# A change to a kernel

A Trainium2 kernel in raw Bass. Each change is traced through the code before it is run; then its result is given, and at the end why.

## The inputs

The reference program's inputs, by name, type and shape:

~~~text
x: float32 [4, 32, 128, 128]
L0_conv_filters: float32 [24, 2, 15, 15]
L0_conv_w1: float32 [32, 768]
L0_conv_b1: float32 [32]
L1_conv_weight: float32 [32, 32, 5, 5]
L2_conv_w1: float32 [32, 128]
L2_conv_b1: float32 [128]
L2_conv_w2: float32 [128, 288]
L2_conv_b2: float32 [288]
L3_conv_weights1: float32 [32, 32, 16, 16]
~~~

## The kernel

This version passes the check below. Parts that the changes do not touch are left out, as marked.

~~~python
import math
from contextlib import ExitStack
import numpy as np
import concourse.bass as bass
from concourse import mybir
from concourse.alu_op_type import AluOpType as ALU
F32 = mybir.dt.float32
F16 = mybir.dt.float16
ACT = mybir.ActivationFunctionType
AX = mybir.AxisListType
ABSMAX = bass.bass_isa.ReduceOp.absmax
B, C, H, W = 4, 32, 128, 128
P = 128
HR, WR = H // 2, W // 2
NPIX = HR * WR
SO = 24
KF = 15
M0 = 4 * SO
TINY = 1e-30
EPS = 1e-5
PADW = WR + 8
ROW = 2 * PADW
PROWS = HR + 7
IMG_RUN = HR * ROW
PLANE = PROWS * ROW + 8
QR = 16
QRUN = QR * ROW
NQ = HR // QR
NG = B * NQ
SLOTS = 4
CQ = C // SLOTS
CHUNK = 512
NCH = NPIX // CHUNK
K1 = 16
K2 = 9
PR1, PC1 = HR + 3, WR + 4
MODES = 16
AHEAD = 2 * SLOTS
BANKS = 4
TT = NPIX // P
def build(nc, xt, xn, fw, w1, lw, v1, v2, w3, w3n, const, basis, ibasis, out):
    es = ExitStack()
    with es:
        def sb(name, shape, dt=F32, stack=es):
            return stack.enter_context(nc.sbuf_tensor(name, shape, dt))
        def sem(name):
            return es.enter_context(nc.semaphore(name))
        X = sb("X", [P, B * NPIX])
# ... lines 49 to 60 left out
        shift = sb("shift", [P, B])
        fmax = sb("fmax", [P, SO])
        fall = sb("fall", [P, SO])
        frec = sb("frec", [P, SO])
        frow = sb("frow", [1, 4, SO])
        fcol = sb("fcol", [M0, 1])
        wmax = sb("wmax", [P, 2])
        wall = sb("wall", [P, 2])
        wrec = sb("wrec", [P, 2])
        wload = sb("wload", [P, C * P])
        mv3 = sb("mv3", [P, B, 2])
        zero16 = sb("zero16", [P, P], F16)
        zero32 = sb("zero32", [P, P])
        s0 = ExitStack()
        patch = sb("patch", [P, SLOTS, QR, 2, PADW], F16, s0)
        fws = sb("fws", [P, 4, M0], F32, s0)
        fwh = sb("fwh", [P, 4, M0], F16, s0)
        fwl = sb("fwl", [P, 4, M0], F16, s0)
        w1h = sb("w1h", [M0, C, P], F16, s0)
        w1l = sb("w1l", [M0, C, P], F16, s0)
        HL = sb("HL", [P, HR, 2, PADW], F16, s0)
        sq = sb("sq", [M0, 2, 2, CHUNK], F32, s0)
        power = sb("power", [M0, 2, CHUNK], F32, s0)
        mag = sb("mag", [M0, 2, CHUNK], F32, s0)
        mhl = sb("mhl", [M0, 4, 2, CHUNK], F16, s0)
        s0.close()
        s1 = ExitStack()
        xin = sb("xin", [P, 2, NPIX], F32, s1)
        t32 = sb("t32", [P, NPIX], F32, s1)
        PH = sb("PH", [P, 2, 2, PR1, PC1], F16, s1)
# ... lines 91 to 111 left out
        G = sb("G", [P, 2, B * C], F32, s3)
        XX = sb("XX", [P, 2, B, 2, C], F32, s3)
        WL = sb("WL", [P, 2, 2, C * C], F32, s3)
        WW = sb("WW", [P, 2, C, 2, C], F32, s3)
        prod = sb("prod", [P, 4, C, 2 * C], F32, s3)
        R = sb("R", [P, 2, B, C], F32, s3)
        LL = sb("LL", [P, 4, B, 4, C], F32, s3)
        s3.close()
        pc = es.enter_context(nc.psum_tensor("pc", [P, 4, CHUNK], F32))
        py = es.enter_context(nc.psum_tensor("py", [P, 2, CHUNK], F32))
        pn = es.enter_context(nc.psum_tensor("pn", [P, CHUNK], F32))
        pw = es.enter_context(nc.psum_tensor("pw", [P, CHUNK], F32))
        planes = nc.dram_tensor("planes", [P, 4, PLANE], F16)
        planes_ap = planes.ap()
        def cc(name):
            at, n = CONST_AT[name]
            return cst[:, at:at + n]
# ... lines 129 to 131 left out
        w1_in = sem("w1_in")
        lw_in = sem("lw_in")
        zeros_set = sem("zeros_set")
# ... lines 135 to 139 left out
        fcol_ready = sem("fcol_ready")
# ... lines 141 to 146 left out
        patch_in = [sem(f"patch_in{i}") for i in range(SLOTS)]
        conv_done = sem("conv_done")
        square_done = sem("square_done")
        power_done = sem("power_done")
        mag_done = sem("mag_done")
        maghl_done = sem("maghl_done")
        y_ready = sem("y_ready")
        group_stat = sem("group_stat")
        mag_hi = sem("mag_hi")
        filters_ready = sem("filters_ready")
        y_out = sem("y_out")
# ... lines 158 to 194 left out
        v_chain = sem("v_chain")
        p_chain = sem("p_chain")
        LASTJOB = 2 + 2 * B
        JOBS = [(1, b) for b in range(B)] + [(2, b) for b in range(B)]
        block = es.enter_context(nc.Block())
        @block.sync
        def _(sp):
            sp.dma_start(cst[:, :], const).then_inc(const_in, 16)
            sp.dma_start(fws[:, :, :].rearrange("p g m -> p (g m)"), fw).then_inc(fw_in, 16)
            for b in range(B):
                sp.dma_start(X[:, b * NPIX:(b + 1) * NPIX], xt[:, b * NPIX:(b + 1) * NPIX]).then_inc(xt_in[b], 16)
                if b == 0:
                    sp.dma_start(wload[0:M0, :], w1).then_inc(w1_in, 16)
            sp.wait_ge(zeros_set, 1)
            for pr in range(2):
                for pcol in range(2):
# ... lines 211 to 217 left out
            sp.wait_ge(w1_split, 1)
            sp.dma_start(wload[:, 0:K1 * P], lw).then_inc(lw_in, 16)
            for b in range(B):
                sp.wait_ge(planes_out, (b + 1) * 64)
                with sp.Fori(0, NQ) as q:
                    with sp.Fori(0, CQ) as cq:
                        for s in range(SLOTS):
                            sp.wait_ge(conv_done, q * (2 * C) + cq * (2 * SLOTS)
                                       + (b * (2 * NQ * C) + 2 * (s - SLOTS + 1) + AHEAD))
                            for plane in range(4):
                                src = bass.AP(planes, cq * (SLOTS * 4 * PLANE) + q * QRUN
                                              + ((b * C + s) * 4 * PLANE + plane * PLANE),
                                              [[ROW, 8], [1, 4], [1, QRUN]])
                                dst = patch[32 * plane:32 * plane + 32, s, :, :, :].rearrange("p r h w -> p (r h w)")
                                sp.dma_start(dst, src).then_inc(patch_in[s], 16)
            sp.wait_ge(y_out, 1 + NG)
            for b in range(B):
                if b >= 2:
# ... lines 236 to 241 left out
            for kt in range(2):
                sp.dma_start(WL[:, kt, 0, :], w3[kt]).then_inc(w3_in, 16)
                sp.dma_start(WL[:, kt, 1, :], w3n[kt]).then_inc(w3_in, 16)
            for s in range(4):
                sp.dma_start(bas[:, s, :], basis[s]).then_inc(bas_in[s], 16)
# ... lines 247 to 262 left out
        def _(gp):
            steps = [0]
            def link(ins):
                steps[0] += 1
                ins.then_inc(p_chain, 1)
                gp.wait_ge(p_chain, steps[0])
            nc.gpsimd.memset(HL[:, :, :, :], 0.0).then_inc(zeros_set, 1)
            nc.gpsimd.memset(zero16[:, :], 0.0)
            nc.gpsimd.memset(wmax[:, :], 0.0)
            nc.gpsimd.memset(zero32[:, :], 0.0).then_inc(zeros_set, 1)
            gp.wait_ge(fmax_ready, 1)
            nc.gpsimd.partition_all_reduce(fall[:, :], fmax[:, :], P, ABSMAX).then_inc(fall_ready, 1)
            gp.wait_ge(wmax_ready, 1)
            nc.gpsimd.partition_all_reduce(wall[:, 0:1], wmax[:, 0:1], P, ABSMAX).then_inc(wall_ready, 1)
            for b in range(B):
                xb = X[:, b * NPIX:(b + 1) * NPIX]
                xb3 = xb.rearrange("p (r w) -> p r w", w=WR)
                hi = HL[:, :, 0, 4:4 + WR]
                lo = HL[:, :, 1, 4:4 + WR]
                if b == 0:
                    gp.wait_ge(staged, 1)
                    gp.wait_ge(zeros_out, 16 * 8)
                else:
                    link(nc.gpsimd.tensor_scalar(xb, xb, rstd[:, b:b + 1], shift[:, b:b + 1], ALU.mult, ALU.add))
                    gp.wait_ge(planes_out, 64 * b)
                    link(nc.gpsimd.tensor_copy(hi, xb3))
                    link(nc.gpsimd.tensor_tensor(lo, xb3, hi, ALU.subtract))
                for a in range(2):
                    for e in range(2):
                        plane = 2 * (1 - a) + (1 - e)
                        at = (3 + a) * ROW - (1 - e)
                        g = 2 * a + e
                        gp.dma_start(planes_ap[b * C:(b + 1) * C, plane, at:at + IMG_RUN],
                                     HL[32 * g:32 * g + 32, :, :, :].rearrange("p r h w -> p (r h w)")
                                     ).then_inc(planes_out, 16)
            gp.wait_ge(wmax_ready, 2)
            nc.gpsimd.partition_all_reduce(wall[:, 1:2], wmax[:, 1:2], P, ABSMAX).then_inc(wall_ready, 1)
            gp.wait_ge(y_out, 1 + NG)
            nc.gpsimd.memset(PH[:, :, :, :, :].rearrange("p k h r w -> p (k h r w)"), 0.0).then_inc(border_clear, 1)
            for b in range(B):
                gp.wait_ge(kmax_ready, b + 1)
                nc.gpsimd.partition_all_reduce(kall[:, :], kmax[:, :], P, ABSMAX).then_inc(kall_ready, 1)
            gp.wait_ge(w3_in, 64)
            for kt in range(2):
                a = WL[:, kt, 0, :].rearrange("p (o i) -> p o i", i=C)
                n = WL[:, kt, 1, :].rearrange("p (o i) -> p o i", i=C)
                link(nc.gpsimd.tensor_tensor(WW[:, kt, :, 0, :], a, n, ALU.add))
                link(nc.gpsimd.tensor_tensor(WW[:, kt, :, 1, :], a, n, ALU.subtract))
            nc.gpsimd.tensor_scalar(WW[:, :, :, :, :].rearrange("p k o t i -> p (k o t i)"),
                                    WW[:, :, :, :, :].rearrange("p k o t i -> p (k o t i)"),
                                    0.5, None, ALU.mult).then_inc(ww_ready, 1)
            gp.wait_ge(ww_ready, 1)
            gp.wait_ge(XX_ready, 2)
            for b in range(B):
                nc.gpsimd.tensor_tensor(
                    prod[:, b, :, :], WW[:, 1, :, :, :].rearrange("p o t i -> p o (t i)"),
                    XX[:, 1, b, :, :].rearrange("p t i -> p (t i)").unsqueeze(1).broadcast_to([P, C, 2 * C]),
                    ALU.mult).then_inc(prod_ready, 1)
        @block.scalar
        def _(act):
            def root(j, n):
                act.wait_ge(var_ready, j + 1)
                nc.scalar.activation(std[:, 0:n], var[:, 0:n], ACT.Sqrt).then_inc(std_ready, 1)
            root(0, B)
            def step(t, k, n=None):
                act.wait_ge(conv_done, t + (1 + AHEAD))
                nc.scalar.activation(sq[:, k % 2, :, :], pc[0:M0, 2 * (k % 2):2 * (k % 2) + 2, :],
                                     ACT.Square).then_inc(square_done, 1)
                act.wait_ge(power_done, t + 1)
                nc.scalar.activation(mag[:, k % 2, :], power[:, k % 2, :], ACT.Sqrt).then_inc(mag_done, 1)
            def group_out(g):
                act.wait_ge(y_ready, g + 1)
                nc.scalar.activation(X[:, bass.ds(g * (2 * CHUNK), 2 * CHUNK)],
                                     py[:, :, :].rearrange("p h n -> p (h n)"), ACT.Identity,
                                     bias=cc("b1"), scale=yscale[:, 0:1]).then_inc(y_out, 1)
            act.wait_ge(const_in, 16)
            act.wait_ge(w1_split, 1)
            step(0, 0)
            step(1, 1)
            with act.Fori(0, NG - 1) as g:
                with act.Fori(0, CQ) as cq:
                    for s in range(2 * SLOTS):
                        step(g * (2 * C) + cq * (2 * SLOTS) + (s + 2), s + 2)
                group_out(g)
            g = NG - 1
            with act.Fori(0, CQ - 1) as cq:
                for s in range(2 * SLOTS):
                    step(cq * (2 * SLOTS) + (g * 2 * C + s + 2), s + 2)
            for s in range(2 * SLOTS - 2):
                step((g * 2 * C) + (CQ - 1) * 2 * SLOTS + s + 2, s + 2)
            group_out(g)
            root(1, B)
            act.wait_ge(norm_ready, 1)
            for b in range(B):
                xb = X[:, b * NPIX:(b + 1) * NPIX]
                nc.scalar.activation(xb, xb, ACT.Identity, bias=shift[:, b:b + 1],
                                     scale=rstd[:, b:b + 1]).then_inc(in_done, 1)
            for k, (layer, b) in enumerate(JOBS):
                root(2 + k, 1)
                act.wait_ge(norm_ready, 2 + k)
                if k < 2:
                    act.wait_ge(border_clear, 1)
                else:
                    act.wait_ge(chunk_done, NCH * (k - 1))
                nc.scalar.activation(PH[:, k % 2, 0, 1:1 + HR, 1:1 + WR],
                                     X[:, b * NPIX:(b + 1) * NPIX].rearrange("p (r w) -> p r w", w=WR),
                                     ACT.Identity, bias=shift[:, 0:1], scale=rstd[:, 0:1]).then_inc(hi_done, 1)
            root(LASTJOB, B)
            with act.Fori(0, TT // 2) as t2:
                for s in range(2):
                    act.wait_ge(xT_done, 2 * t2 + (s + 1 + 2))
                    nc.scalar.activation(xT[:, s, :], py[:, s, :], ACT.Identity).then_inc(xT_out, 1)
        @block.vector
        def _(ve):
            steps = [0]
            def link(ins):
                steps[0] += 1
                ins.then_inc(v_chain, 1)
                ve.wait_ge(v_chain, steps[0])
            def batch_stats(b):
                for i in range(NCH):
                    last = nc.vector.bn_stats(bst[:, i, :], X[:, b * NPIX + i * CHUNK:b * NPIX + (i + 1) * CHUNK])
                link(last)
            def aggregate(to, n):
                for i in range(n):
                    last = nc.vector.bn_aggr(to[:, i, :], bst[:, i * NCH:(i + 1) * NCH, :].rearrange("p n s -> p (n s)"))
                link(last)
            def moments_of(mv, n):
                nc.vector.tensor_copy(mom[:, 0:n, 0], mv[:, 0:n, 0])
                link(nc.vector.tensor_tensor(mom[:, 0:n, 1], mv[:, 0:n, 0], mv[:, 0:n, 0], ALU.mult))
                nc.vector.tensor_tensor(mom[:, 0:n, 1], mom[:, 0:n, 1], mv[:, 0:n, 1], ALU.add).then_inc(moments, 1)
            def finish_norm(j, n, done=None):
                ve.wait_ge(group_sums, j + 1)
                link(nc.vector.tensor_copy(red[:, 0:n, :].rearrange("p n s -> p (n s)"), pn[:, 0:2 * n]))
                link(nc.vector.tensor_tensor(var[:, 0:n], red[:, 0:n, 0], red[:, 0:n, 0], ALU.mult))
                link(nc.vector.tensor_tensor(var[:, 0:n], red[:, 0:n, 1], var[:, 0:n], ALU.subtract))
                nc.vector.tensor_scalar(var[:, 0:n], var[:, 0:n], 0.0, EPS, ALU.max, ALU.add).then_inc(var_ready, 1)
                ve.wait_ge(std_ready, j + 1)
                link(nc.vector.reciprocal(rstd[:, 0:n], std[:, 0:n]))
# ... lines 402 to 408 left out
            nc.vector.tensor_reduce(fmax[:, :], fws[:, :, :].rearrange("p g (x s) -> p s (g x)", s=SO),
                                    AX.X, ALU.max, apply_absolute_value=True).then_inc(fmax_ready, 1)
            for b in range(B):
                ve.wait_ge(xt_in[b], 16)
# ... lines 413 to 418 left out
            ve.wait_ge(fall_ready, 1)
            link(nc.vector.tensor_scalar(fall[:, :], fall[:, :], TINY, None, ALU.max))
            link(nc.vector.reciprocal(frec[:, :], fall[:, :]))
            for i in range(4):
                last = nc.vector.tensor_copy(frow[0:1, i, :], fall[0:1, :])
            last.then_inc(frow_ready, 1)
            link(nc.vector.tensor_tensor(
                fws[:, :, :].rearrange("p g (x s) -> p (g x) s", s=SO),
                fws[:, :, :].rearrange("p g (x s) -> p (g x) s", s=SO),
                frec[:, :].unsqueeze(1).broadcast_to([P, 16, SO]), ALU.mult))
            link(nc.vector.tensor_copy(fwh[:, :, :], fws[:, :, :]))
# ... lines 430 to 434 left out
            ve.wait_ge(zeros_out, 16 * 8)
            link(nc.vector.tensor_copy(HL[:, :, 0, 4:4 + WR], xb3))
            nc.vector.tensor_tensor(HL[:, :, 1, 4:4 + WR], xb3, HL[:, :, 0, 4:4 + WR], ALU.subtract).then_inc(staged, 1)
            ve.wait_ge(fcol_ready, 1)
            link(nc.vector.tensor_copy(fcol[:, :], pw[0:M0, 0:1]))
            ve.wait_ge(w1_in, 16)
            ve.wait_ge(zeros_set, 2)
            link(nc.vector.tensor_scalar(wload[0:M0, :], wload[0:M0, :], fcol[:, 0:1], None, ALU.mult))
            nc.vector.tensor_reduce(wmax[0:M0, 0:1], wload[0:M0, :], AX.X, ALU.max,
                                    apply_absolute_value=True).then_inc(wmax_ready, 1)
            ve.wait_ge(wall_ready, 1)
            link(nc.vector.tensor_scalar(yscale[:, :], wall[:, 0:1], TINY, None, ALU.max))
            link(nc.vector.reciprocal(wrec[:, 0:1], yscale[:, :]))
            link(nc.vector.tensor_scalar(wload[0:M0, :], wload[0:M0, :], wrec[0:M0, 0:1], None, ALU.mult))
            flat_h = w1h[:, :, :].rearrange("p c m -> p (c m)")
            link(nc.vector.tensor_copy(flat_h, wload[0:M0, :]))
            nc.vector.tensor_tensor(w1l[:, :, :].rearrange("p c m -> p (c m)"), wload[0:M0, :], flat_h,
                                    ALU.subtract).then_inc(w1_split, 1)
            ve.wait_ge(lw_in, 16)
            wl = wload[:, 0:K1 * P]
            nc.vector.tensor_reduce(wmax[:, 1:2], wl, AX.X, ALU.max, apply_absolute_value=True).then_inc(wmax_ready, 1)
            def step(t, k):
                ve.wait_ge(square_done, t + 1)
                nc.vector.tensor_tensor(power[:, k % 2, :], sq[:, k % 2, 0, :], sq[:, k % 2, 1, :],
                                        ALU.add).then_inc(power_done, 1)
                ve.wait_ge(mag_done, t + 1)
                nc.vector.tensor_copy(mhl[:, k % 4, 0, :], mag[:, k % 2, :]).then_inc(mag_hi, 1)
                ve.wait_ge(mag_hi, t + 1)
                nc.vector.tensor_tensor(mhl[:, k % 4, 1, :], mag[:, k % 2, :], mhl[:, k % 4, 0, :],
                                        ALU.subtract).then_inc(maghl_done, 1)
            def group_stats(g):
                ve.wait_ge(y_out, g + 2)
                for i in range(2):
                    nc.vector.bn_stats(bst[:, bass.ds(g * 2 + i, 1), :].rearrange("p o s -> p (o s)"),
                                       X[:, bass.ds(g * (2 * CHUNK) + i * CHUNK, CHUNK)]).then_inc(group_stat, 1)
            step(0, 0)
            step(1, 1)
            with ve.Fori(0, NG - 1) as g:
                with ve.Fori(0, CQ) as cq:
                    for s in range(2 * SLOTS):
                        step(g * (2 * C) + cq * (2 * SLOTS) + (s + 2), s + 2)
                group_stats(g)
            g = NG - 1
            with ve.Fori(0, CQ - 1) as cq:
                for s in range(2 * SLOTS):
                    step(cq * (2 * SLOTS) + (g * 2 * C + s + 2), s + 2)
            for s in range(2 * SLOTS - 2):
                step((g * 2 * C) + (CQ - 1) * 2 * SLOTS + s + 2, s + 2)
            group_stats(g)
            ve.wait_ge(group_stat, 2 * NG)
            ve.wait_ge(wall_ready, 2)
            link(nc.vector.tensor_scalar(lscale[:, :], wall[:, 1:2], TINY, None, ALU.max))
            link(nc.vector.reciprocal(wrec[:, 1:2], lscale[:, :]))
            link(nc.vector.tensor_scalar(wl, wl, wrec[:, 1:2], None, ALU.mult))
# ... lines 489 to 500 left out
            def prepare(k):
# ... lines 502 to 510 left out
                if layer == 2:
                    nc.vector.tensor_scalar(pool[:, 0:1], pn[:, 2:3], rstd[:, 0:1], shift[:, 0:1],
                                            ALU.mult, ALU.add).then_inc(pool_ready, 1)
                    filters(k)
                if k < 2:
# ... lines 516 to 539 left out
                for g in range(4):
                    q = rows[32 * g:32 * g + 32]
                    nc.vector.tensor_copy(q[:, :, :, WR + 1], q[:, :, :, WR - g % 2])
                nc.vector.tensor_copy(rows[:, :, :, WR + 2], rows[:, :, :, 2]).then_inc(padded, 1)
            def filters(k):
                b = JOBS[k][1]
                if b == 0:
                    ve.wait_ge(v_in, 32)
                ve.wait_ge(hid_sum, b + 1)
                nc.vector.tensor_scalar(hid[:, :], pw[:, 8:9], cc("vb1"), 0.0, ALU.add, ALU.max).then_inc(hid_ready, 1)
                ve.wait_ge(k_sum, b + 1)
                link(nc.vector.tensor_tensor(k9[:, :], pw[:, 16:16 + K2], cc("vb2"), ALU.add))
                nc.vector.tensor_reduce(kmax[:, :], k9[:, :], AX.X, ALU.max,
                                        apply_absolute_value=True).then_inc(kmax_ready, 1)
                ve.wait_ge(kall_ready, b + 1)
                link(nc.vector.tensor_scalar(kscale[:, b:b + 1], kall[:, :], TINY, None, ALU.max))
# ... lines 556 to 570 left out
            def evict(k):
                layer, b = JOBS[k]
                scale = lscale[:, 0:1] if layer == 1 else kscale[:, b:b + 1]
                for n in range(NCH):
                    ve.wait_ge(chunk_done, NCH * k + n + 1)
                    xc = X[:, b * NPIX + n * CHUNK:b * NPIX + (n + 1) * CHUNK]
                    nc.vector.scalar_tensor_tensor(xc, pc[:, n % 4, :], scale, xc, ALU.mult,
                                                   ALU.add).then_inc(chunk_out, 1)
# ... lines 579 to 592 left out
            with ve.Fori(0, TT // 2) as t2:
                for s in range(2):
                    ve.wait_ge(xT_done, 2 * t2 + (s + 1))
                    for b in range(B):
                        last = nc.vector.tensor_scalar(xg[:, s, b, :], X[:, bass.ds(t2 * (2 * P) + (b * NPIX + s * P), P)],
                                                       rstd[:, b:b + 1], shift[:, b:b + 1], ALU.mult, ALU.add)
                    last.then_inc(xg_ready, 1)
            ve.wait_ge(spec_done, 1)
            cosw = cc("cosw").rearrange("p (k g) -> p k g", k=2)
# ... lines 602 to 634 left out
            for sgn in range(2):
                tab = sinw if sgn else cosw
                for kt in range(2):
                    for g in range(4):
                        last = nc.vector.tensor_scalar(LL[:, 2 * sgn + kt, :, g, :], R[:, kt, :, :],
                                                       tab[:, kt, g:g + 1], None, ALU.mult)
            last.then_inc(LL_ready, 1)
            for n in range(NCH):
                for b in range(B):
                    i = n * B + b
                    ve.wait_ge(inv_done, i + 1)
                    xc = X[:, b * NPIX + n * CHUNK:b * NPIX + (n + 1) * CHUNK]
                    nc.vector.tensor_tensor(xc, xc, pc[:, i % 4, :], ALU.add).then_inc(inv_out, 1)
        @block.tensor
        def _(pe):
            nc.tensor.sem_inc(conv_done, AHEAD)
            nc.tensor.sem_inc(chunk_out, BANKS)
            nc.tensor.sem_inc(y_out, 1)
            nc.tensor.sem_inc(xT_done, 2)
            def stats(j, n, pooled=False):
                pe.wait_ge(moments, j + 1)
                ins = nc.tensor.matmul(pn[:, 0:2 * n], cc("channel" if j == 1 else "group"),
                                       mom[:, 0:n, :].rearrange("p n s -> p (n s)"), start=True, stop=True)
                if pooled:
                    ins = nc.tensor.matmul(pn[:, 2:4], cc("channel"), mom[:, 0:1, :].rearrange("p n s -> p (n s)"),
                                           start=True, stop=True)
                ins.then_inc(group_sums, 1)
            pe.wait_ge(const_in, 16)
            stats(0, B)
            pe.wait_ge(frow_ready, 1)
            nc.tensor.matmul(pw[0:M0, 0:1], frow[0:1, :, :].rearrange("p g s -> p (g s)"), cc("one")[0:1, :],
                             start=True, stop=True).then_inc(fcol_ready, 1)
            pe.wait_ge(fw_split, 1)
            pe.wait_ge(w1_split, 1)
            pe.wait_ge(zeros_set, 2)
            def conv(k, quad, slot):
                half = k % 2
                if half == 0:
                    pe.wait_ge(patch_in[slot], quad * 64 + 64)
                for ri in range(2):
                    mm = 0
                    for kt in range(2):
                        for wt, h in ((fwh, 0), (fwh, 1), (fwl, 0)):
                            last = nc.tensor.matmul(
                                pc[0:M0, 2 * half + ri, :], wt[:, 2 * kt + ri, :],
                                patch[:, slot, 8 * half:8 * half + 8, h, 4 * kt:4 * kt + WR],
                                start=(mm == 0), stop=(mm == 5))
                            mm += 1
                last.then_inc(conv_done, 1)
            def mix(t, k, cq):
                pe.wait_ge(maghl_done, t + 1)
                c = cq * SLOTS + k // 2
                for wt, h in ((w1h, 0), (w1h, 1), (w1l, 0)):
                    lhs = wt[:, bass.ds(c, 1), :].rearrange("p o m -> p (o m)")
                    nc.tensor.matmul(py[:, k % 2, :], lhs, mhl[:, k % 4, h, :], start=False, stop=False)
            def zeros(to, start, stop):
                return nc.tensor.matmul(to, zero16[:, :], zero16[:, :].unsqueeze(1).broadcast_to([P, 4, P]),
                                        start=start, stop=stop)
            def step(g, cq, s, ahead=True):
                t = g * (2 * C) + cq * (2 * SLOTS) + s
                if ahead:
                    pe.wait_ge(square_done, t + 1)
                    co = (s + 2) // 2
                    conv(s + 2, g * CQ + cq + co // SLOTS, co % SLOTS)
                mix(t, s, cq)
            def open_sum(g):
                pe.wait_ge(y_out, g + 1)
                for h in range(2):
                    zeros(py[:, h, :], True, False)
            def close_sum():
                for h in range(2):
                    last = zeros(py[:, h, :], False, True)
                last.then_inc(y_ready, 1)
            conv(0, 0, 0)
            conv(1, 0, 0)
            with pe.Fori(0, NG - 1) as g:
                open_sum(g)
                with pe.Fori(0, CQ) as cq:
                    for s in range(2 * SLOTS):
                        step(g, cq, s)
                close_sum()
            g = NG - 1
            open_sum(g)
            with pe.Fori(0, CQ - 1) as cq:
                for s in range(2 * SLOTS):
                    step(g, cq, s)
            for s in range(2 * SLOTS):
                step(g, CQ - 1, s, ahead=s < 2 * SLOTS - 2)
            close_sum()
            stats(1, B)
            pe.wait_ge(lw_split, 1)
            def block_conv(k, half):
                layer, b = JOBS[k]
                side = 4 if layer == 1 else 3
# ... lines 729 to 732 left out
                with pe.Fori(0, BANKS) as i:
                    pe.wait_ge(chunk_out, i + (NCH * k + BANKS * half + 1))
                    mm, total = 0, 3 * side * side
                    for s in range(side * side):
# ... lines 737 to 741 left out
                        for wt, h in ((hi, 0), (hi, 1), (lo, 0)):
# ... lines 743 to 746 left out
                            mm += 1
                    last.then_inc(chunk_done, 1)
            def filter_net(k):
                b = JOBS[k][1]
                if b == 0:
                    pe.wait_ge(v_in, 32)
                pe.wait_ge(pool_ready, b + 1)
                nc.tensor.matmul(pw[:, 8:9], v1s[:, :], pool[0:C, 0:1], start=True, stop=True).then_inc(hid_sum, 1)
                pe.wait_ge(hid_ready, b + 1)
                for t in range(K2):
                    last = nc.tensor.matmul(pw[:, 16 + t:17 + t], v2s[:, t, :], hid[:, :], start=True, stop=True)
                last.then_inc(k_sum, 1)
            stats(2, 1)
            for k in range(2 * B):
# ... lines 761 to 770 left out
            def transposes(t, s):
                pe.wait_ge(xg_ready, t + 1)
                for b in range(B):
                    last = nc.tensor.transpose(py[:, s % 2, b * P:(b + 1) * P], xg[:, s % 2, b, :], cc("ident"))
                last.then_inc(xT_done, 1)
            def spectrum(t, s, t4):
                pe.wait_ge(xT_out, t + 1)
                pe.wait_ge(bas_in[s], t4 * 16 + 16)
                for m in range(4):
                    last = nc.tensor.matmul(pc[:, m, :], bas[:, s, m * P:(m + 1) * P], xT[:, s % 2, :],
                                            start=False, stop=False)
                last.then_inc(spec_tile, 1)
            transposes(0, 0)
            with pe.Fori(0, TT // 4 - 1) as t4:
# ... lines 785 to 792 left out
            for m in range(4):
                last = zeros(pc[:, m, :], False, True)
            last.then_inc(spec_done, 1)
            pe.wait_ge(G_ready, 2)
            perm = cc("mirror").rearrange("p (i o m) -> p i o m", i=2, o=2)
            for o in range(2):
                for i in range(2):
                    last = nc.tensor.matmul(pn[:, o * P:(o + 1) * P], perm[:, i, o, :], G[:, i, :],
                                            start=(i == 0), stop=(i == 1))
            last.then_inc(Gn_ready, 1)
            pe.wait_ge(LL_ready, 1)
            for n in range(NCH):
                pe.wait_ge(ibas_in[n % 2], 16 * (n // 2 + 1))
                for b in range(B):
# ... lines 807 to 809 left out
                    for m in range(4):
                        last = nc.tensor.matmul(pc[:, i % 4, :], LL[:, m, b, :, :].rearrange("p g o -> p (g o)"),
                                                ibas[:, n % 2, m, :], start=(m == 0), stop=(m == 3))
                    last.then_inc(inv_done, 1)
def _const_columns():
    widths = [("group", P), ("channel", P), ("ident", P), ("mirror", 4 * P), ("taps", K2 * 4 * K2), ("chan", C),
              ("cosw", 8), ("sinw", 8), ("one", 1), ("b1", 1), ("vb1", 1), ("vb2", K2)]
    at, where = 0, {}
    for name, n in widths:
        where[name] = (at, n)
        at += n
    return where, at
CONST_AT, CONST_COLS = _const_columns()
# ... lines 823 to 851 left out
def _bases():
    m = np.arange(MODES * MODES)
    pos = np.arange(NPIX)
    turns = (m[:, None] // MODES * (pos[None, :] // WR) + m[:, None] % MODES * (pos[None, :] % WR)) % HR
    angle = 2 * math.pi * turns / HR
    cas = np.stack([np.cos(angle) + np.sin(angle), np.cos(angle) - np.sin(angle)]).reshape(4, P, NPIX)
    basis = cas.reshape(4 * P, TT, P).transpose(1, 2, 0)
    ibasis = cas.reshape(4, P, NCH, CHUNK).transpose(2, 1, 0, 3).reshape(NCH, P, 4 * CHUNK)
    return np.ascontiguousarray(basis, np.float32), np.ascontiguousarray(ibasis, np.float32)
def _phases(v):
    v = v.reshape(B, C, HR, 2, WR, 2).transpose(3, 5, 1, 0, 2, 4)
    return np.ascontiguousarray(v).reshape(P, B * NPIX)
def _filters(f):
    out = np.zeros((P, 2, 2, 2, 2, SO), f.dtype)
    for p in range(P):
        i2, plane, j2 = p // 4 % 8, p // 32, p % 4
        i, j = 2 * i2 + plane // 2, 2 * j2 + plane % 2
        for kt in range(2):
            for a in range(2):
                for e in range(2):
                    dx, dy = i - a, 8 * kt + j - e
                    if 0 <= dx < KF and 0 <= dy < KF:
                        out[p, kt, :, a, e, :] = f[:, :, dy, dx].T
    return out.reshape(P, 4 * M0)
def _mix(w):
    out = np.zeros((4, SO, C, 4, C), w.dtype)
    for g in range(4):
        out[g, :, :, g, :] = w.reshape(C, C, SO).transpose(2, 1, 0)
    return out.reshape(M0, C * P)
def _blocks(w):
    out = np.zeros((2, 2, C, 4, 4, 2, 2, C), w.dtype)
    for a in range(2):
        for e in range(2):
            for sy in range(4):
                for sx in range(4):
                    for oa in range(2):
                        for oe in range(2):
                            i = 3 - (2 * (sy - 1) + a - oa)
                            j = 3 - (2 * (sx - 1) + e - oe)
                            if 0 <= i < 5 and 0 <= j < 5:
                                out[a, e, :, sy, sx, oa, oe, :] = w[:, :, i, j].T
    return out.reshape(P, K1 * P)
def _modes(w):
    n = np.roll(np.flip(w, (-2, -1)), (1, 1), (-2, -1))
    return [np.ascontiguousarray(v.transpose(2, 3, 1, 0)).reshape(2, P, C * C) for v in (w, n)]
def kernel(x, L0_conv_filters, L0_conv_w1, L0_conv_b1, L1_conv_weight, L2_conv_w1, L2_conv_b1, L2_conv_w2,
# ... lines 898 to 902 left out
    parts["b1"] = np.tile(np.asarray(L0_conv_b1), 4)[:, None]
    parts["vb1"] = np.asarray(L2_conv_b1)[:, None]
    parts["vb2"] = np.tile(np.asarray(L2_conv_b2).reshape(C, K2), (4, 1))
    const = np.zeros((P, CONST_COLS), np.float32)
    for name, (at, n) in CONST_AT.items():
# ... lines 908 to 910 left out
    arrays = {
# ... lines 912 to 917 left out
        "v2": np.ascontiguousarray(np.tile(np.asarray(L2_conv_w2).reshape(P, C, K2).transpose(0, 2, 1),
# ... lines 919 to 926 left out
    t = {n: nc.dram_tensor(n, a.shape, F32, kind="ExternalInput").ap() for n, a in arrays.items()}
    out = nc.dram_tensor("out", (P, B * NPIX), F32, kind="ExternalOutput").ap()
# ... lines 929 to 934 left out
~~~

## The check

Each version is built for the chip and then run in the instruction-level simulator with its race detector on. The run must end, and the outputs must be finite and agree with the reference within bounds. A version can fail by a data race, a semaphore race, a deadlock, NaN or inf, wrong values, a read of memory that it has not written, or a refusal by the build. The simulator fills memory that was never written with NaN and refuses most reads of bytes that still belong to an earlier tile.

## Change 1, to the kernel above

~~~diff
--- before.py
+++ after.py
@@ -35,7 +35,10 @@
 K2 = 9
 PR1, PC1 = HR + 3, WR + 4
 MODES = 16
-AHEAD = 2 * SLOTS
+NPAIR = C // 2
+STEPS = 3 * NPAIR
+BODY = 3 * SLOTS // 2
+AHEAD = BODY
 BANKS = 4
 TT = NPIX // P
 def build(nc, xt, xn, fw, w1, lw, v1, v2, w3, w3n, const, basis, ibasis, out):
@@ -62,8 +65,9 @@
         fmax = sb("fmax", [P, SO])
         fall = sb("fall", [P, SO])
         frec = sb("frec", [P, SO])
-        frow = sb("frow", [1, 4, SO])
-        fcol = sb("fcol", [M0, 1])
+        frow = sb("frow", [1, 4 * SO])
+        frows = sb("frows", [1, 2, P])
+        fcol = sb("fcol", [P, 2])
         wmax = sb("wmax", [P, 2])
         wall = sb("wall", [P, 2])
         wrec = sb("wrec", [P, 2])
@@ -76,13 +80,14 @@
         fws = sb("fws", [P, 4, M0], F32, s0)
         fwh = sb("fwh", [P, 4, M0], F16, s0)
         fwl = sb("fwl", [P, 4, M0], F16, s0)
-        w1h = sb("w1h", [M0, C, P], F16, s0)
-        w1l = sb("w1l", [M0, C, P], F16, s0)
+        w1h = sb("w1h", [P, NPAIR, 2, P], F16, s0)
+        w1l = sb("w1l", [P, NPAIR, 2, P], F16, s0)
+        w1x = sb("w1x", [P, 2, 2, P], F16, s0)
         HL = sb("HL", [P, HR, 2, PADW], F16, s0)
-        sq = sb("sq", [M0, 2, 2, CHUNK], F32, s0)
-        power = sb("power", [M0, 2, CHUNK], F32, s0)
-        mag = sb("mag", [M0, 2, CHUNK], F32, s0)
-        mhl = sb("mhl", [M0, 4, 2, CHUNK], F16, s0)
+        sq = sb("sq", [P, 2, 2, CHUNK], F32, s0)
+        power = sb("power", [P, 2, CHUNK], F32, s0)
+        mag = sb("mag", [P, 2, CHUNK], F32, s0)
+        mhl = sb("mhl", [P, 3, 2, CHUNK], F16, s0)
         s0.close()
         s1 = ExitStack()
         xin = sb("xin", [P, 2, NPIX], F32, s1)
@@ -150,6 +155,8 @@
         power_done = sem("power_done")
         mag_done = sem("mag_done")
         maghl_done = sem("maghl_done")
+        w1x_ready = sem("w1x_ready")
+        w1x_free = sem("w1x_free")
         y_ready = sem("y_ready")
         group_stat = sem("group_stat")
         mag_hi = sem("mag_hi")
@@ -204,7 +211,7 @@
             for b in range(B):
                 sp.dma_start(X[:, b * NPIX:(b + 1) * NPIX], xt[:, b * NPIX:(b + 1) * NPIX]).then_inc(xt_in[b], 16)
                 if b == 0:
-                    sp.dma_start(wload[0:M0, :], w1).then_inc(w1_in, 16)
+                    sp.dma_start(wload[:, :], w1).then_inc(w1_in, 16)
             sp.wait_ge(zeros_set, 1)
             for pr in range(2):
                 for pcol in range(2):
@@ -222,8 +229,8 @@
                 with sp.Fori(0, NQ) as q:
                     with sp.Fori(0, CQ) as cq:
                         for s in range(SLOTS):
-                            sp.wait_ge(conv_done, q * (2 * C) + cq * (2 * SLOTS)
-                                       + (b * (2 * NQ * C) + 2 * (s - SLOTS + 1) + AHEAD))
+                            sp.wait_ge(conv_done, q * STEPS + cq * BODY
+                                       + (b * NQ * STEPS + 3 * (s // 2 - 1) + AHEAD))
                             for plane in range(4):
                                 src = bass.AP(planes, cq * (SLOTS * 4 * PLANE) + q * QRUN
                                               + ((b * C + s) * 4 * PLANE + plane * PLANE),
@@ -268,7 +275,6 @@
                 gp.wait_ge(p_chain, steps[0])
             nc.gpsimd.memset(HL[:, :, :, :], 0.0).then_inc(zeros_set, 1)
             nc.gpsimd.memset(zero16[:, :], 0.0)
-            nc.gpsimd.memset(wmax[:, :], 0.0)
             nc.gpsimd.memset(zero32[:, :], 0.0).then_inc(zeros_set, 1)
             gp.wait_ge(fmax_ready, 1)
             nc.gpsimd.partition_all_reduce(fall[:, :], fmax[:, :], P, ABSMAX).then_inc(fall_ready, 1)
@@ -326,7 +332,7 @@
             root(0, B)
             def step(t, k, n=None):
                 act.wait_ge(conv_done, t + (1 + AHEAD))
-                nc.scalar.activation(sq[:, k % 2, :, :], pc[0:M0, 2 * (k % 2):2 * (k % 2) + 2, :],
+                nc.scalar.activation(sq[:, k % 2, :, :], pc[:, 2 * (k % 2):2 * (k % 2) + 2, :],
                                      ACT.Square).then_inc(square_done, 1)
                 act.wait_ge(power_done, t + 1)
                 nc.scalar.activation(mag[:, k % 2, :], power[:, k % 2, :], ACT.Sqrt).then_inc(mag_done, 1)
@@ -341,15 +347,15 @@
             step(1, 1)
             with act.Fori(0, NG - 1) as g:
                 with act.Fori(0, CQ) as cq:
-                    for s in range(2 * SLOTS):
-                        step(g * (2 * C) + cq * (2 * SLOTS) + (s + 2), s + 2)
+                    for s in range(BODY):
+                        step(g * STEPS + cq * BODY + (s + 2), s + 2)
                 group_out(g)
             g = NG - 1
             with act.Fori(0, CQ - 1) as cq:
-                for s in range(2 * SLOTS):
-                    step(cq * (2 * SLOTS) + (g * 2 * C + s + 2), s + 2)
-            for s in range(2 * SLOTS - 2):
-                step((g * 2 * C) + (CQ - 1) * 2 * SLOTS + s + 2, s + 2)
+                for s in range(BODY):
+                    step(cq * BODY + (g * STEPS + s + 2), s + 2)
+            for s in range(BODY - 2):
+                step(g * STEPS + (CQ - 1) * BODY + s + 2, s + 2)
             group_out(g)
             root(1, B)
             act.wait_ge(norm_ready, 1)
@@ -420,7 +426,12 @@
             link(nc.vector.tensor_scalar(fall[:, :], fall[:, :], TINY, None, ALU.max))
             link(nc.vector.reciprocal(frec[:, :], fall[:, :]))
             for i in range(4):
-                last = nc.vector.tensor_copy(frow[0:1, i, :], fall[0:1, :])
+                last = nc.vector.tensor_copy(frow[0:1, i * SO:(i + 1) * SO], fall[0:1, :])
+            link(last)
+            for i in range(2):
+                nc.vector.tensor_copy(frows[0:1, 0, i * 64:(i + 1) * 64], frow[0:1, 0:64])
+            for i in range(4):
+                last = nc.vector.tensor_copy(frows[0:1, 1, i * 32:(i + 1) * 32], frow[0:1, 64:M0])
             last.then_inc(frow_ready, 1)
             link(nc.vector.tensor_tensor(
                 fws[:, :, :].rearrange("p g (x s) -> p (g x) s", s=SO),
@@ -436,50 +447,59 @@
             link(nc.vector.tensor_copy(HL[:, :, 0, 4:4 + WR], xb3))
             nc.vector.tensor_tensor(HL[:, :, 1, 4:4 + WR], xb3, HL[:, :, 0, 4:4 + WR], ALU.subtract).then_inc(staged, 1)
             ve.wait_ge(fcol_ready, 1)
-            link(nc.vector.tensor_copy(fcol[:, :], pw[0:M0, 0:1]))
+            link(nc.vector.tensor_copy(fcol[:, :], pw[:, 0:2]))
             ve.wait_ge(w1_in, 16)
-            ve.wait_ge(zeros_set, 2)
-            link(nc.vector.tensor_scalar(wload[0:M0, :], wload[0:M0, :], fcol[:, 0:1], None, ALU.mult))
-            nc.vector.tensor_reduce(wmax[0:M0, 0:1], wload[0:M0, :], AX.X, ALU.max,
+            w1s = wload[:, :].rearrange("p (n t m) -> p n t m", n=NPAIR, t=2)
+            nc.vector.tensor_scalar(w1s[:, :, 0, :], w1s[:, :, 0, :], fcol[:, 0:1], None, ALU.mult)
+            link(nc.vector.tensor_scalar(w1s[:, :, 1, :], w1s[:, :, 1, :], fcol[:, 1:2], None, ALU.mult))
+            nc.vector.tensor_reduce(wmax[:, 0:1], wload[:, :], AX.X, ALU.max,
                                     apply_absolute_value=True).then_inc(wmax_ready, 1)
             ve.wait_ge(wall_ready, 1)
             link(nc.vector.tensor_scalar(yscale[:, :], wall[:, 0:1], TINY, None, ALU.max))
             link(nc.vector.reciprocal(wrec[:, 0:1], yscale[:, :]))
-            link(nc.vector.tensor_scalar(wload[0:M0, :], wload[0:M0, :], wrec[0:M0, 0:1], None, ALU.mult))
-            flat_h = w1h[:, :, :].rearrange("p c m -> p (c m)")
-            link(nc.vector.tensor_copy(flat_h, wload[0:M0, :]))
-            nc.vector.tensor_tensor(w1l[:, :, :].rearrange("p c m -> p (c m)"), wload[0:M0, :], flat_h,
+            link(nc.vector.tensor_scalar(wload[:, :], wload[:, :], wrec[:, 0:1], None, ALU.mult))
+            flat_h = w1h[:, :, :, :].rearrange("p n t m -> p (n t m)")
+            link(nc.vector.tensor_copy(flat_h, wload[:, :]))
+            nc.vector.tensor_tensor(w1l[:, :, :, :].rearrange("p n t m -> p (n t m)"), wload[:, :], flat_h,
                                     ALU.subtract).then_inc(w1_split, 1)
             ve.wait_ge(lw_in, 16)
             wl = wload[:, 0:K1 * P]
             nc.vector.tensor_reduce(wmax[:, 1:2], wl, AX.X, ALU.max, apply_absolute_value=True).then_inc(wmax_ready, 1)
-            def step(t, k):
+            def step(g, cq, k):
+                t = g * STEPS + cq * BODY + k
+                if k % 3 == 2:
+                    pair = k // 3
+                    ve.wait_ge(w1x_free, g * NPAIR + cq * 2 + (pair + 1))
+                    for i, wt in enumerate((w1h, w1l)):
+                        nc.vector.tensor_copy(w1x[:, pair, i, :],
+                                              wt[:, bass.ds(cq * 2 + pair, 1), 1, :].rearrange("p o m -> p (o m)")
+                                              ).then_inc(w1x_ready, 1)
                 ve.wait_ge(square_done, t + 1)
                 nc.vector.tensor_tensor(power[:, k % 2, :], sq[:, k % 2, 0, :], sq[:, k % 2, 1, :],
                                         ALU.add).then_inc(power_done, 1)
                 ve.wait_ge(mag_done, t + 1)
-                nc.vector.tensor_copy(mhl[:, k % 4, 0, :], mag[:, k % 2, :]).then_inc(mag_hi, 1)
+                nc.vector.tensor_copy(mhl[:, k % 3, 0, :], mag[:, k % 2, :]).then_inc(mag_hi, 1)
                 ve.wait_ge(mag_hi, t + 1)
-                nc.vector.tensor_tensor(mhl[:, k % 4, 1, :], mag[:, k % 2, :], mhl[:, k % 4, 0, :],
+                nc.vector.tensor_tensor(mhl[:, k % 3, 1, :], mag[:, k % 2, :], mhl[:, k % 3, 0, :],
                                         ALU.subtract).then_inc(maghl_done, 1)
             def group_stats(g):
                 ve.wait_ge(y_out, g + 2)
                 for i in range(2):
                     nc.vector.bn_stats(bst[:, bass.ds(g * 2 + i, 1), :].rearrange("p o s -> p (o s)"),
                                        X[:, bass.ds(g * (2 * CHUNK) + i * CHUNK, CHUNK)]).then_inc(group_stat, 1)
-            step(0, 0)
-            step(1, 1)
+            step(0, 0, 0)
+            step(0, 0, 1)
             with ve.Fori(0, NG - 1) as g:
                 with ve.Fori(0, CQ) as cq:
-                    for s in range(2 * SLOTS):
-                        step(g * (2 * C) + cq * (2 * SLOTS) + (s + 2), s + 2)
+                    for s in range(BODY):
+                        step(g, cq, s + 2)
                 group_stats(g)
             g = NG - 1
             with ve.Fori(0, CQ - 1) as cq:
-                for s in range(2 * SLOTS):
-                    step(cq * (2 * SLOTS) + (g * 2 * C + s + 2), s + 2)
-            for s in range(2 * SLOTS - 2):
-                step((g * 2 * C) + (CQ - 1) * 2 * SLOTS + s + 2, s + 2)
+                for s in range(BODY):
+                    step(g, cq, s + 2)
+            for s in range(BODY - 2):
+                step(g, CQ - 1, s + 2)
             group_stats(g)
             ve.wait_ge(group_stat, 2 * NG)
             ve.wait_ge(wall_ready, 2)
@@ -649,6 +669,7 @@
         def _(pe):
             nc.tensor.sem_inc(conv_done, AHEAD)
             nc.tensor.sem_inc(chunk_out, BANKS)
+            nc.tensor.sem_inc(w1x_free, 2)
             nc.tensor.sem_inc(y_out, 1)
             nc.tensor.sem_inc(xT_done, 2)
             def stats(j, n, pooled=False):
@@ -662,41 +683,56 @@
             pe.wait_ge(const_in, 16)
             stats(0, B)
             pe.wait_ge(frow_ready, 1)
-            nc.tensor.matmul(pw[0:M0, 0:1], frow[0:1, :, :].rearrange("p g s -> p (g s)"), cc("one")[0:1, :],
-                             start=True, stop=True).then_inc(fcol_ready, 1)
+            for i in range(2):
+                last = nc.tensor.matmul(pw[:, i:i + 1], frows[0:1, i, :], cc("one")[0:1, :], start=True, stop=True)
+            last.then_inc(fcol_ready, 1)
             pe.wait_ge(fw_split, 1)
             pe.wait_ge(w1_split, 1)
             pe.wait_ge(zeros_set, 2)
-            def conv(k, quad, slot):
-                half = k % 2
-                if half == 0:
-                    pe.wait_ge(patch_in[slot], quad * 64 + 64)
+            def conv(k, quad):
+                pair, kind = k // 3, k % 3
+                slot = [(2 * pair + j) % SLOTS for j in range(2)]
+                if kind == 0:
+                    for j in range(2):
+                        pe.wait_ge(patch_in[slot[j]], quad * 64 + 64)
+                if kind < 2:
+                    tiles = [(64 * j, 0, 64, slot[j], kind) for j in range(2)]
+                else:
+                    tiles = [(32 * j, 64, 32, slot[j % 2], j // 2) for j in range(4)]
                 for ri in range(2):
                     mm = 0
                     for kt in range(2):
                         for wt, h in ((fwh, 0), (fwh, 1), (fwl, 0)):
-                            last = nc.tensor.matmul(
-                                pc[0:M0, 2 * half + ri, :], wt[:, 2 * kt + ri, :],
-                                patch[:, slot, 8 * half:8 * half + 8, h, 4 * kt:4 * kt + WR],
-                                start=(mm == 0), stop=(mm == 5))
+                            for at, first, n, sl, half in tiles:
+                                last = nc.tensor.matmul(
+                                    pc[at:at + n, 2 * (k % 2) + ri, :], wt[:, 2 * kt + ri, first:first + n],
+                                    patch[:, sl, 8 * half:8 * half + 8, h, 4 * kt:4 * kt + WR],
+                                    start=(mm == 0), stop=(mm == 5))
                             mm += 1
                 last.then_inc(conv_done, 1)
-            def mix(t, k, cq):
-                pe.wait_ge(maghl_done, t + 1)
-                c = cq * SLOTS + k // 2
-                for wt, h in ((w1h, 0), (w1h, 1), (w1l, 0)):
-                    lhs = wt[:, bass.ds(c, 1), :].rearrange("p o m -> p (o m)")
-                    nc.tensor.matmul(py[:, k % 2, :], lhs, mhl[:, k % 4, h, :], start=False, stop=False)
+            def mix(g, cq, k):
+                pe.wait_ge(maghl_done, g * STEPS + cq * BODY + (k + 1))
+                pair, kind = k // 3, k % 3
+                if kind < 2:
+                    for wt, h in ((w1h, 0), (w1h, 1), (w1l, 0)):
+                        lhs = wt[:, bass.ds(cq * 2 + pair, 1), 0, :].rearrange("p o m -> p (o m)")
+                        nc.tensor.matmul(py[:, kind, :], lhs, mhl[:, k % 3, h, :], start=False, stop=False)
+                else:
+                    pe.wait_ge(w1x_ready, g * (2 * NPAIR) + cq * 4 + (2 * pair + 2))
+                    for i, h in ((0, 0), (0, 1), (1, 0)):
+                        for half in range(2):
+                            rows = slice(64 * half, 64 * half + 64)
+                            last = nc.tensor.matmul(py[:, half, :], w1x[rows, pair, i, :], mhl[rows, k % 3, h, :],
+                                                    start=False, stop=False)
+                    last.then_inc(w1x_free, 1)
             def zeros(to, start, stop):
                 return nc.tensor.matmul(to, zero16[:, :], zero16[:, :].unsqueeze(1).broadcast_to([P, 4, P]),
                                         start=start, stop=stop)
             def step(g, cq, s, ahead=True):
-                t = g * (2 * C) + cq * (2 * SLOTS) + s
                 if ahead:
-                    pe.wait_ge(square_done, t + 1)
-                    co = (s + 2) // 2
-                    conv(s + 2, g * CQ + cq + co // SLOTS, co % SLOTS)
-                mix(t, s, cq)
+                    pe.wait_ge(square_done, g * STEPS + cq * BODY + (s + 1))
+                    conv(s + 2, g * CQ + cq + (s + 2) // BODY)
+                mix(g, cq, s)
             def open_sum(g):
                 pe.wait_ge(y_out, g + 1)
                 for h in range(2):
@@ -705,21 +741,21 @@
                 for h in range(2):
                     last = zeros(py[:, h, :], False, True)
                 last.then_inc(y_ready, 1)
-            conv(0, 0, 0)
-            conv(1, 0, 0)
+            conv(0, 0)
+            conv(1, 0)
             with pe.Fori(0, NG - 1) as g:
                 open_sum(g)
                 with pe.Fori(0, CQ) as cq:
-                    for s in range(2 * SLOTS):
+                    for s in range(BODY):
                         step(g, cq, s)
                 close_sum()
             g = NG - 1
             open_sum(g)
             with pe.Fori(0, CQ - 1) as cq:
-                for s in range(2 * SLOTS):
+                for s in range(BODY):
                     step(g, cq, s)
-            for s in range(2 * SLOTS):
-                step(g, CQ - 1, s, ahead=s < 2 * SLOTS - 2)
+            for s in range(BODY):
+                step(g, CQ - 1, s, ahead=s < BODY - 2)
             close_sum()
             stats(1, B)
             pe.wait_ge(lw_split, 1)
@@ -874,10 +910,14 @@
                         out[p, kt, :, a, e, :] = f[:, :, dy, dx].T
     return out.reshape(P, 4 * M0)
 def _mix(w):
-    out = np.zeros((4, SO, C, 4, C), w.dtype)
+    one = np.zeros((C, 4, SO, 4, C), w.dtype)
     for g in range(4):
-        out[g, :, :, g, :] = w.reshape(C, C, SO).transpose(2, 1, 0)
-    return out.reshape(M0, C * P)
+        one[:, g, :, g, :] = w.reshape(C, C, SO).transpose(1, 2, 0)
+    one = one.reshape(NPAIR, 2, M0, P)
+    out = np.empty((P, NPAIR, 2, P), w.dtype)
+    out[:, :, 0] = one[:, :, :64].transpose(1, 2, 0, 3).reshape(P, NPAIR, P)
+    out[:, :, 1] = np.concatenate([one[:, :, 64:].transpose(1, 2, 0, 3).reshape(64, NPAIR, P)] * 2)
+    return out.reshape(P, C * P)
 def _blocks(w):
     out = np.zeros((2, 2, C, 4, 4, 2, 2, C), w.dtype)
     for a in range(2):
~~~

### Trace

1. The diff, hunk by hunk.
- Constants: NPAIR=16, STEPS=48, BODY=6, AHEAD=6.
- Buffers: `frow` becomes flat, `frows` is new, `fcol` is [P,2], `w1h`/`w1l` are [P,16,2,P], `w1x` is new, `sq`/`power`/`mag` take 128 rows, and `mhl` has 3 slots.
- Semaphores: `w1x_ready` and `w1x_free`.
- sync: `w1` fills all of `wload`, and the patch waits on `conv_done` change.
- gpsimd: the memset of `wmax` goes.
- scalar: Square reads `pc[:, ...]`; loop counts change.
- vector: builds `frows`, applies two column scalings, drops the `zeros_set` wait, copies into `w1x`, and uses `mhl[:, k % 3]`.
- tensor: two fcol matmuls, column-tiled conv into `pc`, mix with 64-row tiles into `py`.
- host: `_mix` repacks.

2. Host layout. `one` reshapes to (16, 2, 96, 128), meaning pair, member, filter row, output. Part 0 transposes to (2,64,16,128), so partition p holds member p//64, filter row p%64. Part 1 is (2,32,16,128), giving 64 rows, concatenated twice; partition p holds member (p%64)//32, row 64+p%32. The result is 128 x 4096, which is what `wload[:, :]` takes.

3. Do the conv tiles match it? For kinds 0 and 1, `(64 * j, 0, 64, slot[j], kind)` puts member j at partition 64j with filter columns 0:64. For kind 2, `(32 * j, 64, 32, slot[j % 2], j // 2)` gives partitions 0-31 member 0 half 0, 32-63 member 1 half 0, 64-95 member 0 half 1, and 96-127 member 1 half 1. Rows 0:64 are thus half 0 and 64:128 half 1, each ordered member then row. That is the order of `w1x` on both halves, and `py[:, half, :]` takes the right half. The layouts agree.

4. Scale column. `frow` holds four copies of the 24 values. `frows[0,0]` is frow[0:64] twice, matching p%64; `frows[0,1]` is frow[64:96] four times, matching 64+p%32. `link(last)` stands between the writes of `frow` and its reads. The two matmuls write `pw[:, 0:1]` and `pw[:, 1:2]` with start=True. The second clears bits of the bank but no data, and nothing accumulates there. `fcol` then copies `pw[:, 0:2]`, which is fully written.

5. Removed memset and wait. `wmax` rows 96-127 needed the zero earlier; now `tensor_reduce(wmax[:, 0:1], wload[:, :])` writes all 128 rows. Column 1 is written in full before its reduction. The removed `zeros_set` wait on the vector engine guarded that memset. PE keeps `pe.wait_ge(zeros_set, 2)` for `zero16`, and the vector write to `HL` follows `zeros_out`, which follows the HL memset. Nothing in the printed lines is left unguarded.

6. Are several accumulation groups open in one bank legal? With kind 0, bank 2*(k%2)+ri gets start=True at partitions 0-63, then start=True at 64-127. In the Trainium skill's page on PSUM, `first_mm` clears the bank only on the quadrants written, and groups in different quadrants are independent. The 64- and 32-row tiles are exact quadrant multiples, so no clear touches a neighbour. The outputs start at 0/32/64/96, positions that the TensorE page allows. All 128 rows are written before Square reads `pc[:, ...]`.

7. Row tiles in mix. Kind 2 uses w1x and mhl both at partition 0 or both at 64, K=64. Could two row tiles hit one bank together? Half 0 always goes to `py[:, 0, :]`, half 1 to `py[:, 1, :]`, which are separate 2 KiB banks. Neighbours are conv, the kind 0/1 mixes or `zeros`, all K=128, which use every row group and so share rows with the earlier tile. In the unpipelined tail, mix(4) writes bank py1 at full height, then kind 2 writes py0 from rows 0-63 and py1 from rows 64-127. The latter reuses rows that mix(4) held, so it comes behind it.

8. Patch slots. AHEAD=6, and step t leaves `conv_done` at 7+t. The sync wait at q=cq=0 is 3 for s=0,1 and 6 for s=2,3, both met at once. At cq=1, s=0,1 needs 9, meaning t=2 done, the last reader of slots 0,1; s=2,3 needs 12, t=5 done. Middle trip b=1,q=0,cq=0: 192+3 = 195, which is t=188, the last step of pair 62, whose successor (pair 63) uses slots 2,3. Right. The last trip has q=3, cq=7, b=3, s=3: 144+42+576+6 = 768, t=761, the last step of pair 253, previous user of slots 2,3. PE waits `quad * 64 + 64` on both slots at kind 0. For s=4, k=6 gives pair 2, slots 0,1, and quad+1. The next fill of a slot cannot start before PE has passed that wait, so increments of two fills cannot mix.

9. Does the three-slot `mhl` suffice? Step t+3 overwrites slot t%3. That write follows `mag_done` for t+3, hence Square, hence conv(t+3). PE issues conv(t+3) in step t+1, after mix(t) from step t. TensorE's MATMULs complete in program order, says the Trainium skill on TensorE, so conv's increment implies mix(t) has finished reading. At a group end, k=6 overwrites the slot of k=3: conv(6) is issued in step 4, after mix(3). It holds there too, and in the tail, where every last write still has its conv in front.

10. `w1x` counting. Let u = g*16+cq*2+pair. The writer waits `w1x_free` >= u+1. PE starts it at 2 and adds one per use, so u=2 waits 3, use 0 finished. Two slots, right. Last: u=255 waits 256, use 253. The reader waits 32g+4cq+2pair+2 = 2u+2, both copies. The vector calls cover k=2..7, and only 2 and 5 meet `k % 3 == 2`, so pair is 0 or 1; the last trip's k=2..5 includes both. Cycle? Vector at u waits for a mix six steps back, whose `maghl_done` was already issued. None.

11. `w1l` is written with only `w1_split` and later read by the vector engine. A same-engine read needs a wait: `ve.wait_ge(lw_in, 16)` follows a DMA that sync issues only after `w1_split`. `w1h` is linked.

12. Parity: BODY and STEPS are even and multiples of 3, so k%2 and k%3 agree with global t. PE's `square_done` wait, g*48+cq*6+s+1, frees exactly the bank pair that conv(s+2) takes. The group_out order is unchanged: mix(5) needs maghl for k=5, made before the vector stops at `y_out`.

13. Space: s0 gains 1024 (w1x) and loses 2048 (mhl); the base gains 1024 for `frows` and 4 for `fcol`. Growth is small; hidden stages prevent a total. Stage reuse follows the last `y_out`, after all mixes.

14. One form is new: `wt[:, bass.ds(...), 0, :].rearrange("p o m -> p (o m)")` merges a size-1 dim whose step is 256 elements, where it used to be 128. With one element in o, the addresses are 128 contiguous values. The Trainium skill does not say how the builder treats it.

15. Weighing: no fault was found. The riskiest new access is `mhl` with three slots, closed by conv(t+3) standing after mix(t) with in-order completion. Residual risk is the builder's view of size-1 merges and column tiles at 96. The forecast is a pass.

Verdict before the run: it passes the check (chance of passing: 86 in 100).

### Result

The version passed the check.

## Why change 1 passed

A near version failed with a data race:

~~~text
RaceCondition: Single-core race (core 0)
READ(w1h) without proper synchronization with prior op WRITE(w1h) which is DVE instruction #72, but this READ is only synchronized with DVE instructions through #68.
Prior Instruction I-1084 : DVE TensorCopy wait:S[v_chain]>=20 out=[dt.float16@w1h_set:[[4096, 128], [1, 4096]]] in=[dt.float32@wload_set:[[4096, 128], [1, 4096]]]  update:S[v_chain]++1
Current Instruction I-685 :  PL TensorCopy out=[dt.float16@w1x_set:[[512, 128], [1, 128]]] in=[dt.float16@w1h_set:R[Pool_tmp_692][[4096, 128], [1, 128]]]  update:S[w1x_ready]++1
~~~

From that version to this one (the hunks that bear on the fault; one other is left out):

~~~diff
--- before.py
+++ after.py
@@ -302,13 +302,4 @@
                                      HL[32 * g:32 * g + 32, :, :, :].rearrange("p r h w -> p (r h w)")
                                      ).then_inc(planes_out, 16)
-            with gp.Fori(0, NG) as g:
-                with gp.Fori(0, CQ) as cq:
-                    for ps in range(2):
-                        gp.wait_ge(w1x_free, g * NPAIR + cq * 2 + (ps + 1))
-                        for i, wt in enumerate((w1h, w1l)):
-                            nc.gpsimd.tensor_copy(
-                                w1x[:, ps, i, :],
-                                wt[:, bass.ds(cq * 2 + ps, 1), 1, :].rearrange("p o m -> p (o m)")
-                            ).then_inc(w1x_ready, 1)
             gp.wait_ge(wmax_ready, 2)
             nc.gpsimd.partition_all_reduce(wall[:, 1:2], wmax[:, 1:2], P, ABSMAX).then_inc(wall_ready, 1)
@@ -475,5 +466,13 @@
             wl = wload[:, 0:K1 * P]
             nc.vector.tensor_reduce(wmax[:, 1:2], wl, AX.X, ALU.max, apply_absolute_value=True).then_inc(wmax_ready, 1)
-            def step(t, k):
+            def step(g, cq, k):
+                t = g * STEPS + cq * BODY + k
+                if k % 3 == 2:
+                    pair = k // 3
+                    ve.wait_ge(w1x_free, g * NPAIR + cq * 2 + (pair + 1))
+                    for i, wt in enumerate((w1h, w1l)):
+                        nc.vector.tensor_copy(w1x[:, pair, i, :],
+                                              wt[:, bass.ds(cq * 2 + pair, 1), 1, :].rearrange("p o m -> p (o m)")
+                                              ).then_inc(w1x_ready, 1)
                 ve.wait_ge(square_done, t + 1)
                 nc.vector.tensor_tensor(power[:, k % 2, :], sq[:, k % 2, 0, :], sq[:, k % 2, 1, :],
~~~

The easiest place to break was the new read of `w1h` and `w1l` that fills `w1x`. Both tables are written late on the vector engine; `w1_split` announces the pair.

The near version copied on gpsimd. Before that loop gpsimd had waited for `wmax_ready` at 1, which covers the vector queue only up to the reduction into `wmax[:, 0:1]`. The first two waits on `w1x_free`, at 1 and 2, need no mix to have run, because the tensor engine starts it at 2. The message fits: the Pool copy I-685 is ordered through DVE instruction #68, while I-1084, the TensorCopy into `w1h`, is #72. The four after the reduction are the max, the reciprocal, the scaling and that copy. `w1l` is written one instruction later and was equally unprotected; the message names only `w1h`.

Here the copies sit in the vector `step`. `link` makes the queue wait on `v_chain` after the `w1h` copy. For `w1l`, `ve.wait_ge(lw_in, 16)` stands before every step, and sync issues that load only after `sp.wait_ge(w1_split, 1)`. Reuse of `w1x` is held by `w1x_free`, and its readers by `w1x_ready`.

The deciding rule is that a reader needs a wait on something that follows the write or, on the same engine, an explicit drain between them. The message shows it across engines; the Trainium skill says a same-engine read after write on VectorE needs it too.

On a chip. No chip run of this version is shown, and a pass in the simulator leaves that open.

The trace in hindsight. The forecast was right. Step 11 decided it: it found the order for `w1l` through `lw_in` and `w1_split`, and noted that `w1h` is linked. Step 10 closed the two slots of `w1x` with correct counts. Step 15 ranks `mhl` as the riskiest access, while the near version broke on the source tables of `w1x`, which step 11 had closed. The pass settles the doubt of step 14 about merging the size-1 dimension, the residual doubt of step 15 about tiles at 96, and the space total that step 13 could not form from the left-out stages.

To carry over. When a new copy reads tables that another part of the kernel prepares, find the wait on the copying engine that follows the last write of each table; a wait on a slot-free semaphore that its start above zero already meets gives no such order.
